# A change to a kernel

A Trainium2 kernel in Tile for eight cores. Each change is traced through the code before it is run; then its result is given, and at the end why.

## The inputs

From the reference program:

~~~python
kernel_name = 'mk_decoder_preln_d1_seqx_r8_5a46d4'
~~~

The reference program's inputs, by name, type and shape, before any split over the cores:

~~~text
x: bfloat16 [32, 128, 128]
ctx_1024: bfloat16 [32, 128, 128]
L0_attn_W_attn: bfloat16 [384, 128]
L0_attn_b_attn: bfloat16 [384]
L0_attn_W_proj: bfloat16 [128, 128]
L0_attn_b_proj: bfloat16 [128]
L0_xattn_Wk: bfloat16 [128, 128]
L0_xattn_Wv: bfloat16 [128, 128]
L0_xattn_bv: bfloat16 [128]
L0_xattn_Wq: bfloat16 [128, 128]
L0_xattn_bq: bfloat16 [128]
L0_xattn_Wo: bfloat16 [128, 128]
L0_xattn_bo: bfloat16 [128]
L0_ffn_router_w: bfloat16 [8, 128]
L0_ffn_w_gate: bfloat16 [8, 128, 256]
L0_ffn_w_up: bfloat16 [8, 128, 256]
L0_ffn_w_down: bfloat16 [8, 256, 128]
L0_ffn_sw_gate: bfloat16 [128, 256]
L0_ffn_sw_up: bfloat16 [128, 256]
L0_ffn_sw_down: bfloat16 [256, 128]
L0_ffn_gate_w: bfloat16 [1, 128]
~~~

## The kernel

This version passes the check below.

~~~python
import numpy as np
from contextlib import ExitStack
import concourse.bass as bass
import concourse.tile as tile
from concourse import mybir
from concourse.kernels.custom_comms.mesh import tile_mesh_allgather_device
F32 = mybir.dt.float32
I32 = mybir.dt.int32
BF = mybir.dt.bfloat16
FH = mybir.dt.float16
ALU = mybir.AluOpType
ACT = mybir.ActivationFunctionType
AX = mybir.AxisListType
ENG = mybir.EngineType
B, T, C, NH, HD, E, F = 4, 128, 128, 16, 8, 8, 256
G, GB = 2, 2
GT = GB * T
SC1 = float(1.0 / np.sqrt(HD))
SC2 = float(1.0 / np.sqrt(C))
LATE_ROUTER = 7000.0
BEFORE_SILU = 9000.0
RD_LO, RD_HI = 1e-30, 1e28
def input_shard_spec():
    s = (("core_a", "core_b", "hbm"), None, None)
    return {"x": s, "ctx_1024": s}
def _consts():
    d2 = np.arange(0, HD // 2, dtype=np.float32)
    theta = (1.0 / 10000.0 ** (2.0 * d2 / HD)).astype(np.float32)
    ang = np.einsum("n,d->nd", np.arange(1, T + 1, dtype=np.float32), theta)
    ang = np.concatenate([ang, ang], axis=-1)
    f = (np.cos(ang) + np.sin(ang)).astype(np.float32)
    frep = np.tile(f.T, (NH, 1)).astype(np.float32)
    perm = np.arange(T).reshape(T // 2, 2).T.reshape(-1)
    fq = np.zeros((128, 4, T), np.float32)
    for c in range(128):
        fq[c, (c % 32) // 8] = frep[c, perm]
    cf = np.concatenate([frep, fq.reshape(128, -1)], axis=1).astype(np.float32)
    sh = np.zeros((128, GB, 2, 128), np.float16)
    for b in range(GB):
        for j in range(2):
            for p in range(64):
                sh[64 * j + p, b, j, 64 * b + p] = 1.0
    return cf, sh.reshape(128, -1)
class Op:
    def __init__(self, eng, dur, fn, deps, uses):
        self.engs = eng if isinstance(eng, tuple) else (eng,)
        self.durs = dur if isinstance(dur, tuple) else (dur,)
        self.fns = fn if isinstance(fn, tuple) else (fn,)
        self.uses, self.deps = uses, list(dict.fromkeys(d for d in deps if d is not None))
        self.end = self.start = self.prio = None
        self.eng, self.dur, self.fn = self.engs[0], min(self.durs), self.fns[0]
class Psum:
    def __init__(self, pool, tag, shape, dt, name):
        self.args, self.tag, self.pool, self.t, self.users, self.held = (shape, dt, name), tag, pool, None, [], False
        self.last = None
    def __getitem__(self, key):
        if self.t is None:
            shape, dt, name = self.args
            self.t = self.pool.tile(shape, dt, name=name, tag=self.tag)
        return self.t[key]
class Plan:
    HOP = {"PE": 197.0, "ACT": 155.0, "DVE": 165.0, "POOL": 170.0, "DMA": 0.0}
    SAME = {"PE": 3.0, "ACT": 143.0, "DVE": 127.0, "POOL": 130.0, "DMA": 0.0}
    LOOK = 30.0
    SPARE = 1.5
    WARM_AT = 1500.0
    def __init__(self, slots):
        self.ops, self.slots = [], slots
        self.warm_end = self.warm_fn = None
    def op(self, eng, dur, fn, deps=(), uses=(), bias=0.0, after=0.0):
        o = Op(eng, dur, fn, list(deps), list(uses))
        o.bias, o.after, o.idx = bias, after, len(self.ops)
        for u in o.uses:
            u.users.append(o)
        self.ops.append(o)
        return o
    def order(self):
        ops = self.ops
        succ = {o: [] for o in ops}
        for o in ops:
            for d in o.deps:
                succ[d].append(o)
        def prio(o):
            if o.prio is None:
                o.prio = o.dur + max([self.HOP[o.eng] * 0.7 + prio(n) for n in succ[o]], default=0.0)
            return o.prio
        for o in ops:
            prio(o)
        free = {e: 0.0 for e in self.HOP}
        slot_free = {t: [0.0] * n for t, n in self.slots.items()}
        wait = {o: len(o.deps) for o in ops}
        ready, done, n_warm = [o for o in ops if not o.deps], [], 0
        if self.warm_end is not None:
            slot_free["d"].clear()
        while len(done) < len(ops) + n_warm:
            cands = {e: [] for e in free}
            for o in ready:
                t0 = o.after
                ok = True
                for u in o.uses:
                    if not u.held:
                        if not slot_free[u.tag]:
                            ok = False
                            break
                        t0 = max(t0, min(slot_free[u.tag]) + 200.0)
                if not ok:
                    continue
                opts = []
                banks = [u.last for u in o.uses if u.last is not None]
                for k, e in enumerate(o.engs):
                    t = max([t0, free[e]] + [d.end + (self.SAME[e] if d.eng == e else self.HOP[d.eng]) for d in o.deps]
                            + [d.end + (0.0 if d.eng == e else self.HOP[d.eng]) for d in banks])
                    opts.append((t + o.durs[k] + (self.SPARE * o.durs[k] if e == "DVE" else 0.0), t, k, e))
                end, t, k, e = min(opts)
                cands[e].append((t, o, k))
            best = None
            for e, cs in cands.items():
                if cs:
                    t0 = min(c[0] for c in cs)
                    t, o, k = max((c for c in cs if c[0] <= t0 + self.LOOK), key=lambda c: (c[1].prio + c[1].bias - c[0] + t0, -c[1].idx))
                    if best is None or t < best[0]:
                        best = (t, o, k)
            assert best is not None, "no instruction can be placed"
            t, o, k = best
            if o.engs[0] == "PE":
                if o is self.warm_end:
                    slot_free["d"].append(free["PE"])
                    self.warm_end = None
                while self.warm_end is not None:
                    start = max(free["PE"], self.WARM_AT)
                    w = Op("PE", 110.0 if start < 5000.0 else 70.0, self.warm_fn, [], [])
                    if start + w.dur + 60.0 > t:
                        break
                    w.start, w.end, w.idx = start, start + w.dur, -1
                    free["PE"] = w.end
                    done.append(w)
                    n_warm += 1
            o.eng, o.dur, o.fn = o.engs[k], o.durs[k], o.fns[k]
            o.start, o.end = t, t + o.dur
            if o.eng != "DMA":
                free[o.eng] = o.end
            for u in o.uses:
                u.last = o
                if not u.held:
                    u.held = True
                    slot_free[u.tag].remove(min(slot_free[u.tag]))
                if all(x.end is not None for x in u.users):
                    slot_free[u.tag].append(max(x.end for x in u.users))
            ready.remove(o)
            done.append(o)
            for n in succ[o]:
                wait[n] -= 1
                if wait[n] == 0:
                    ready.append(n)
        done.sort(key=lambda o: (o.start, o.idx))
        return done
def kernel(tc: tile.TileContext, ins: dict, outs: list) -> None:
    nc = tc.nc
    out = outs[0]
    cf_np, sh_np = _consts()
    cf_d = nc.inline_tensor(cf_np, name="const_f32")
    sh_d = nc.inline_tensor(sh_np, name="const_shift")
    V, S, PE, GP = nc.vector, nc.scalar, nc.tensor, nc.gpsimd
    with ExitStack() as es:
        P = es.enter_context(tc.tile_pool(name="persist", bufs=1))
        W = es.enter_context(tc.tile_pool(name="work", bufs=2))
        PM = es.enter_context(tc.psum_pool(name="ps_b", bufs=6))
        PA = es.enter_context(tc.psum_pool(name="ps_acc", bufs=1))
        PD = es.enter_context(tc.psum_pool(name="ps_warm", bufs=1))
        def load(eng, shape, dt, src, name):
            t = P.tile(shape, dt, name=name)
            eng.dma_start(out=t[:], in_=src)
            return t
        x_sb = P.tile([128, B, C], BF, name="x_sb")
        xv = ins["x"][:].rearrange("b t d -> t b d")
        nc.sync.dma_start(out=x_sb[:, 0:2, :], in_=xv[:, 0:2, :])
        wat = load(nc.scalar, [128, 3, C], BF, ins["L0_attn_W_attn"][:].rearrange("(g c) d -> c g d", g=3), "wat")
        S.preload_act_table_set("natural_log_exp_and_others")
        batt = load(nc.sync, [128, 3], BF, ins["L0_attn_b_attn"][:].rearrange("(g c) -> c g", g=3), "batt")
        ones = P.tile([128, 128], BF, name="ones")
        GP.memset(ones[:], 1.0)
        ih = P.tile([128, 128], FH, name="ih")
        ib = P.tile([128, 128], BF, name="ib")
        for dst in (ib, ih):
            GP.affine_select(out=dst[:], in_=ones[:], pattern=[[-1, 128]], compare_op=ALU.is_equal, fill=0.0,
                             base=0, channel_multiplier=1)
        cf = load(nc.sync, [128, 5 * T], F32, cf_d[:, :], "cf")
        nc.sync.dma_start(out=x_sb[:, 2:4, :], in_=xv[:, 2:4, :])
        ctx_sb = load(nc.gpsimd, [128, B, C], BF, ins["ctx_1024"][:].rearrange("b t d -> t b d"), "ctx_sb")
        wkx = load(nc.gpsimd, [128, C], BF, ins["L0_xattn_Wk"][:], "wkx")
        wqx = P.tile([128, C + 1], BF, name="wqx")
        nc.gpsimd.dma_start(out=wqx[:, 0:C], in_=ins["L0_xattn_Wq"][:])
        nc.sync.dma_start(out=wqx[:, C:C + 1], in_=ins["L0_xattn_bq"][:].unsqueeze(1))
        wox = load(nc.sync, [128, C], BF, ins["L0_xattn_Wo"][:], "wox")
        wvx = load(nc.sync, [128, C], BF, ins["L0_xattn_Wv"][:], "wvx")
        bvx = load(nc.sync, [128, 1], BF, ins["L0_xattn_bv"][:].unsqueeze(1), "bvx")
        wpr = load(nc.sync, [128, C], BF, ins["L0_attn_W_proj"][:], "wpr")
        borow = load(nc.sync, [1, C], BF, ins["L0_xattn_bo"][:].unsqueeze(0), "borow")
        bprow = load(nc.sync, [1, C], BF, ins["L0_attn_b_proj"][:].unsqueeze(0), "bprow")
        rw = P.tile([9, C], BF, name="rw")
        nc.sync.dma_start(out=rw[0:8, :], in_=ins["L0_ffn_router_w"][:])
        nc.sync.dma_start(out=rw[8:9, :], in_=ins["L0_ffn_gate_w"][:])
        wg = P.tile([128, 9, F], BF, name="wg")
        wu = P.tile([128, 9, F], BF, name="wu")
        wd = P.tile([128, 9, 2, C], BF, name="wd")
        nc.sync.dma_start(out=wg[:, 0:8, :], in_=ins["L0_ffn_w_gate"][:].rearrange("e d f -> d e f"))
        nc.sync.dma_start(out=wg[:, 8, :], in_=ins["L0_ffn_sw_gate"][:])
        nc.sync.dma_start(out=wu[:, 0:8, :], in_=ins["L0_ffn_w_up"][:].rearrange("e d f -> d e f"))
        nc.sync.dma_start(out=wu[:, 8, :], in_=ins["L0_ffn_sw_up"][:])
        nc.sync.dma_start(out=wd[:, 0:8, :, :], in_=ins["L0_ffn_w_down"][:].rearrange("e (k p) d -> p e k d", p=128))
        nc.sync.dma_start(out=wd[:, 8, :, :], in_=ins["L0_ffn_sw_down"][:].rearrange("(k p) d -> p k d", p=128))
        shf = load(nc.sync, [128, 2 * GB * C], FH, sh_d[:, :], "shf")
        pmat_t = P.tile([128, 2, T // 2], BF, name="pmat_t")
        GP.affine_select(out=pmat_t[:], in_=ones[:].rearrange("k (j p) -> k j p", j=2), pattern=[[-1, 2], [-2, T // 2]],
                         compare_op=ALU.is_equal, fill=0.0, base=0, channel_multiplier=1)
        tri_t = P.tile([128, 2, T // 2], BF, name="tri_t")
        GP.affine_select(out=tri_t[:], in_=ones[:].rearrange("k (j p) -> k j p", j=2), pattern=[[1, 2], [2, T // 2]],
                         compare_op=ALU.is_ge, fill=0.0, base=0, channel_multiplier=-1)
        pmat, tri = pmat_t[:].rearrange("k j p -> k (j p)"), tri_t[:].rearrange("k j p -> k (j p)")
        eps = P.tile([128, 1], F32, name="eps")
        V.memset(eps[:], 1e-5)
        vaug = P.tile([128, B, NH, HD + 1], FH, name="vaug")
        V.memset(vaug[:], 1.0)
        v2 = P.tile([128, B, C + 1], BF, name="v2")
        V.memset(v2[:], 1.0)
        onesb = ones
        frep, fq = cf[:, 0:T], cf[:, T:5 * T].rearrange("c (h t) -> c h t", h=4)
        def sb(shape, dt, name):
            return P.tile(shape, dt, name=name)
        def pm_(shape, dt, name):
            return Psum(PM, "b", shape, dt, name)
        PL = Plan({"b": 6, "y": 1, "d": 1})
        lean = [0.0]
        def op1(*a, **k):
            k["bias"] = k.get("bias", 0.0) + lean[0]
            return PL.op(*a, **k)
        op = op1
        dx = [op("DMA", 0, None, after=t) for t in (2450, 2450, 4600, 4600)]
        dwat = op("DMA", 0, None, after=3150)
        dcf = op("DMA", 0, None, after=4300)
        dctx = op("DMA", 0, None, after=5300)
        dw = op("DMA", 0, None, after=6300)
        drow = op("DMA", 0, None, after=7300)
        did = op("DMA", 0, None, after=3000)
        def norm(src, srcdep, dst, name, uses=(), eng="DVE", durs=(200, 223), newton=False):
            st, mv, rs = sb([128, 6], F32, "st" + name), sb([128, 2], F32, "mv" + name), sb([128, 1], F32, "rs" + name)
            a = op("DVE", durs[0], lambda: V.bn_stats(out=st[:], in_=src()), [srcdep], uses)
            m = a = op("DVE", 75, lambda: V.bn_aggr(out=mv[:], in_=st[:]), [a])
            if newton:
                ve, t = sb([128, 1], F32, "ve" + name), sb([128, 1], F32, "tn" + name)
                pl = lambda f, a: op("POOL", 148, f, [a], bias=-3000.0)
                a = pl(lambda: GP.tensor_scalar(out=ve[:], in0=mv[:, 1:2], scalar1=1e-5, scalar2=None, op0=ALU.add), a)
                a = pl(lambda: GP.tensor_scalar(out=rs[:].bitcast(I32), in0=ve[:].bitcast(I32), scalar1=-0.5, scalar2=1597463007.0,
                                                op0=ALU.mult, op1=ALU.add), a)
                for _ in range(3):
                    a = pl(lambda: GP.tensor_tensor(out=t[:], in0=rs[:], in1=rs[:], op=ALU.mult), a)
                    a = pl(lambda: GP.tensor_tensor(out=t[:], in0=t[:], in1=ve[:], op=ALU.mult), a)
                    a = pl(lambda: GP.tensor_scalar(out=t[:], in0=t[:], scalar1=-0.5, scalar2=1.5, op0=ALU.mult, op1=ALU.add), a)
                    a = pl(lambda: GP.tensor_tensor(out=rs[:], in0=rs[:], in1=t[:], op=ALU.mult), a)
            else:
                a = op("ACT", 188, lambda: S.activation(out=rs[:], in_=mv[:, 1:2], func=ACT.Ln, bias=eps[:]), [a])
                a = op("ACT", 94, lambda: S.activation(out=rs[:], in_=rs[:], func=ACT.Exp, scale=-0.5), [a])
                exps.append(a)
            E_ = V if eng == "DVE" else GP
            return op(eng, durs[1], lambda: E_.tensor_scalar(out=dst, in0=src(), scalar1=mv[:, 0:1], scalar2=rs[:], op0=ALU.subtract, op1=ALU.mult), [a, m], uses)
        def evac(dst, src, deps, uses, dur=(158, 131), **k):
            return op(("ACT", "DVE"), dur, (lambda: S.copy(out=dst, in_=src()), lambda: V.tensor_copy(out=dst, in_=src())), deps, uses, **k)
        def transp(dst, src, dep, name):
            tp = pm_([128, T], FH, "tp" + name)
            a = op("PE", 70, lambda: PE.transpose(tp[:], src, ih[:]), [dep, did], [tp])
            return evac(dst, lambda: tp[:], [a], [tp])
        exps, lates = [], []
        yb = [Psum(PA, "y", [128, NH, 16], F32, f"y{b}") for b in range(B)]
        wT_ps = pm_([128, 3, C], BF, "wT_ps")
        wT = sb([128, 4, C], BF, "wT")
        a = None
        for i in range(3):
            a = op("PE", 70, lambda i=i: PE.transpose(wT_ps[:, i, :], wat[:, i, :], ib[:]), [dwat, did], [wT_ps])
        owT = evac(wT[:, 0:3, :], lambda: wT_ps[:], [a], [wT_ps], (371, 460))
        qm, kT, xT = [sb([128, 4, T], FH, f"qm{b}") for b in range(B)], [sb([128, T], FH, f"kT{b}") for b in range(B)], [sb([128, T], FH, f"xT{b}") for b in range(B)]
        oq, ok_, ov_ = [None] * B, [None] * B, [None] * B
        def qkv(b):
            xn = sb([128, C], FH, f"xn1_{b}")
            pool = b >= 2
            a = norm(lambda: x_sb[:, b, :], dx[b], xn[:], f"a{b}", eng="POOL" if pool else "DVE", durs=(202, 763 if pool else 223))
            x_ = transp(xT[b][:], xn[:], a, f"a{b}")
            ps = pm_([128, 3, T], F32, f"qkv{b}")
            a = op("PE", 70, lambda: PE.matmul(ps[:, 1], lhsT=wT[:, 1, :], rhs=xT[b][:], start=True, stop=True), [x_, owT], [ps])
            a = op("PE", 70, lambda: PE.matmul(ps[:, 0], lhsT=wT[:, 0, :], rhs=xT[b][:].rearrange("c (p j) -> c j p", j=2), start=True, stop=True), [a], [ps])
            a = op("PE", 70, lambda: PE.matmul(ps[:, 2], lhsT=xT[b][:], rhs=wT[:, 2, :], start=True, stop=True), [a], [ps])
            ok_[b] = op("DVE", 263, lambda: V.scalar_tensor_tensor(out=kT[b][:], in0=ps[:, 1], scalar=batt[:, 1:2], in1=frep, op0=ALU.add, op1=ALU.mult), [a, dcf], [ps])
            oq[b] = op("DVE", 663, lambda: V.scalar_tensor_tensor(out=qm[b][:], in0=ps[:, 0].unsqueeze(1).to_broadcast([128, 4, T]), scalar=batt[:, 0:1], in1=fq,
                                                                  op0=ALU.add, op1=ALU.mult), [a, dcf], [ps])
            ov_[b] = evac(vaug[:, b, :, 0:HD], lambda: ps[:, 2].rearrange("k (h d) -> k h d", h=NH), [a], [ps], (158, 200))
        oav = [None] * B
        def attn(b):
            prev, spss, scores = [], [pm_([128, 4, T], F32, f"s{b}{j}") for j in range(4)], []
            for j0 in range(0, 4, 2):
                def score(j0=j0):
                    for j in (j0, j0 + 1):
                        PE.matmul(spss[j][:], lhsT=kT[b][32 * j:32 * j + 32, :], rhs=qm[b][32 * j:32 * j + 32, :, :], start=True, stop=True)
                scores += [op("PE", 260, score, [oq[b], ok_[b]], spss[j0:j0 + 2])] * 2
            for j in range(4):
                sps = spss[j]
                pt, pm = sb([128, 4, T], BF, f"pt{b}{j}"), sb([128, 4, T], BF, f"pm{b}{j}")
                a = op("ACT", 478, lambda sps=sps, pt=pt: S.activation(out=pt[:], in_=sps[:], func=ACT.Exp, scale=SC1), [scores[j]], [sps])
                exps.append(a)
                a = op(("POOL", "DVE"), (607, 335), (
                    lambda pt=pt, pm=pm: GP.affine_select(
                        out=pm[:].rearrange("k h (j p) -> k h j p", j=2), in_=pt[:].rearrange("k h (j p) -> k h j p", j=2),
                        pattern=[[0, 4], [1, 2], [2, T // 2]], compare_op=ALU.is_ge, fill=0.0, base=0, channel_multiplier=-1),
                    lambda pt=pt, pm=pm: V.tensor_tensor(out=pm[:], in0=pt[:], in1=tri.unsqueeze(1).to_broadcast([128, 4, T]), op=ALU.mult)), [a])
                def av(j=j, pm=pm):
                    for hh in range(4):
                        h = j * 4 + hh
                        PE.matmul(yb[b][:, h, 0:HD + 1], lhsT=pm[:, hh, :], rhs=vaug[:, b, h, :], start=True, stop=True)
                prev.append(op("PE", 110, av, [a, ov_[b]], [yb[b]]))
            oav[b] = prev
        bp4, mb, kpT = sb([1, C], BF, "bp4"), sb([128, 2 * C + 1], BF, "mb"), sb([128, B, T], FH, "kpT")
        ctxT, bk, rwT, bo = sb([128, B + 1, T], BF, "ctxT"), sb([128, B], F32, "bk"), sb([128, 9], BF, "rwT"), sb([128, C], F32, "bo")
        def prep():
            r = {}
            wps = pm_([128, C], BF, "wps")
            a = op("PE", 70, lambda: PE.transpose(wps[:], wpr[:], ib[:]), [dw], [wps])
            r["wp"] = a = evac(wT[:, 3, :], lambda: wps[:], [a], [wps])
            bps = pm_([1, C], F32, "bps")
            a = op("PE", 70, lambda: PE.matmul(bps[:], lhsT=batt[:, 2:3], rhs=wT[:, 3, :], start=True, stop=False), [a], [bps])
            a = op("PE", 70, lambda: PE.matmul(bps[:], lhsT=ones[0:1, 0:1], rhs=bprow[:], start=False, stop=True), [a, drow], [bps])
            r["bp"] = evac(bp4[:], lambda: bps[:], [a], [bps], (158, 198))
            ctp = pm_([128, B + 1, T], BF, "ctp")
            def tps():
                for b in range(B):
                    PE.transpose(ctp[:, b, :], ctx_sb[:, b, :], ib[:])
                PE.transpose(ctp[:, B, :], wox[:], ib[:])
            a = op("PE", 320, tps, [dctx, dw], [ctp])
            oc = evac(ctxT[:], lambda: ctp[:], [a], [ctp], (584, 750))
            mps = pm_([128, 2 * C + 1], F32, "mps")
            a = op("PE", 70, lambda: PE.matmul(mps[:, 0:C + 1], lhsT=wkx[:], rhs=wqx[:], start=True, stop=True), [dw], [mps])
            a = op("PE", 70, lambda: PE.matmul(mps[:, C + 1:2 * C + 1], lhsT=wvx[:], rhs=ctxT[:, B, :], start=True, stop=True), [oc, a], [mps])
            om = evac(mb[:], lambda: mps[:], [a], [mps], (290, 332))
            b2s = pm_([128, C], F32, "b2s")
            a = op("PE", 70, lambda: PE.matmul(b2s[:], lhsT=bvx[:].to_broadcast([128, 128]), rhs=ctxT[:, B, :], start=True, stop=False), [oc], [b2s])
            a = op("PE", 70, lambda: PE.matmul(b2s[:], lhsT=ones[0:1, :], rhs=borow[:], start=False, stop=True), [a, drow], [b2s])
            ob = evac(bo[:], lambda: b2s[:], [a], [b2s], (158, 198))
            kps = pm_([128, B, T], F32, "kps")
            a = op("PE", 240, lambda: PE.matmul(kps[:], lhsT=mb[:, 0:C], rhs=ctxT[:, 0:B, :], start=True, stop=True), [om], [kps])
            r["k"] = evac(kpT[:], lambda: kps[:], [a], [kps], (478, 602))
            v2ps = pm_([128, B, C], F32, "v2ps")
            def vm():
                for b in range(B):
                    PE.matmul(v2ps[:, b, :], lhsT=ctxT[:, b, :], rhs=mb[:, C + 1:2 * C + 1], start=True, stop=True)
            a = op("PE", 240, vm, [om], [v2ps])
            r["v"] = op("DVE", 602, lambda: V.tensor_tensor(out=v2[:, :, 0:C], in0=v2ps[:], in1=bo[:].unsqueeze(1).to_broadcast([128, B, C]), op=ALU.add), [a, ob], [v2ps])
            bkps = pm_([128, B + 8], F32, "bkps")
            def bm():
                for b in range(B):
                    PE.matmul(bkps[:, b:b + 1], lhsT=ctxT[:, b, :], rhs=mb[:, C:C + 1], start=True, stop=True)
            a = op("PE", 110, bm, [om], [bkps])
            r["bk"] = op("DVE", 69, lambda: V.tensor_scalar(out=bk[:], in0=bkps[:, 0:B], scalar1=SC2, scalar2=None, op0=ALU.mult), [a], [bkps])
            rwp = pm_([128, 16], BF, "rwp")
            a = op("PE", 91, lambda: PE.transpose(rwp[:, 0:9], rw[:], ib[0:9, 0:9]), [drow], [rwp])
            r["rw"] = op("DVE", 69, lambda: V.tensor_copy(out=rwT[:], in_=rwp[:, 0:9]), [a], [rwp])
            return r
        x2 = [sb([128, C], F32, f"x2_{b}") for b in range(B)]
        x2h = [sb([128, C], FH, f"x2h_{b}") for b in range(B)]
        xn3 = [sb([128, C], FH, f"xn3_{b}") for b in range(B)]
        n3T = [sb([128, GB, T], FH, f"n3T_{g}") for g in range(G)]
        D = [sb([128, 9, T], FH, f"D_{b}") for b in range(B)]
        rds = [sb([128, GB, NH + 1], F32, f"rds_{g}") for g in range(G)]
        ch = [{} for _ in range(B)]
        y_, yT_, x1_, xn2_, n2T_, p2_, cw_ = ([sb([128] + sh, dt, f"{n}{b}") for b in range(B)] for n, sh, dt in (
            ("y", [NH, HD], FH), ("yT", [T], FH), ("x1", [C], F32), ("xn2", [C], FH), ("n2T", [T], FH), ("p2", [T], BF), ("cw", [9], FH)))
        mx_, nm_, ez_, dn_, kp_, tl_, gt_ = ([sb([128, w], F32, f"{n}{b}") for b in range(B)] for n, w in (
            ("mx", 8), ("nm", 1), ("ez", 9), ("dn", 2), ("keep", 8), ("tl", 8), ("gt", 1)))
        def chain(b, r):
            g, i, late, c = b // GB, b % GB, b >= GB, ch[b]
            y, yT, x1, xn2, n2T, p2, cw = y_[b], yT_[b], x1_[b], xn2_[b], n2T_[b], p2_[b], cw_[b]
            mx, nm, ez, dn, keep, tl, gt = mx_[b], nm_[b], ez_[b], dn_[b], kp_[b], tl_[b], gt_[b]
            rd = rds[g][:, i, 0:NH]
            a = op("DVE", 165, lambda: V.reciprocal(out=rd, in_=yb[b][:, :, HD]), oav[b], [yb[b]])
            a = op("DVE", 202, lambda: V.tensor_tensor(out=y[:], in0=yb[b][:, :, 0:HD], in1=rd.unsqueeze(2).to_broadcast([128, NH, HD]), op=ALU.mult), [a], [yb[b]])
            x1p = pm_([128, C], F32, f"x1p{b}")
            t = transp(yT[:], y[:].rearrange("q h d -> q (h d)"), a, f"y{b}")
            def res():
                PE.matmul(x1p[:], lhsT=pmat, rhs=x_sb[:, b, :], start=True, stop=False)
                PE.matmul(x1p[:], lhsT=ones[0:1, 0:T], rhs=bp4[:], start=False, stop=False)
            a = op("PE", 125, res, [a, r["bp"]], [x1p])
            a = op("PE", 70, lambda: PE.matmul(x1p[:], lhsT=yT[:], rhs=wT[:, 3, :], start=False, stop=True), [t, a], [x1p])
            n = norm(lambda: x1p[:], a, xn2[:], f"b{b}", [x1p], durs=(198, 319))
            ox1 = evac(x1[:], lambda: x1p[:], [a], [x1p], (158, 198))
            a = transp(n2T[:], xn2[:], n, f"b{b}")
            s2 = pm_([128, T], F32, f"s2_{b}")
            a = op("PE", 70, lambda: PE.matmul(s2[:], lhsT=kpT[:, b, :], rhs=n2T[:], start=True, stop=True), [a, r["k"]], [s2])
            a = op("ACT", 251, lambda: S.activation(out=p2[:], in_=s2[:], func=ACT.Exp, bias=bk[:, b:b + 1], scale=SC2), [a, r["bk"]], [s2])
            exps.append(a)
            o2 = pm_([128, C + 1], F32, f"o2_{b}")
            a = op("PE", 70, lambda: PE.matmul(o2[:], lhsT=p2[:], rhs=v2[:, b, :], start=True, stop=True), [a, r["v"]], [o2])
            rd2 = rds[g][:, i, NH:NH + 1]
            c["rd"] = a = op("DVE", 71, lambda: V.reciprocal(out=rd2, in_=o2[:, C:C + 1]), [a], [o2])
            a = op("DVE", 263, lambda: V.scalar_tensor_tensor(out=x2[b][:], in0=o2[:, 0:C], scalar=rd2, in1=x1[:], op0=ALU.mult, op1=ALU.add), [a, ox1], [o2])
            lean[0] += LATE_ROUTER if late else 0.0
            c["x2h"] = op(("POOL", "ACT"), (230, 170), (lambda: GP.tensor_copy(out=x2h[b][:], in_=x2[b][:]), lambda: S.copy(out=x2h[b][:], in_=x2[b][:])), [a])
            c["xn3"] = a = norm(lambda: x2[b][:], a, xn3[b][:], f"c{b}", durs=(202, 256), newton=b == 3)
            c["n3T"] = a = transp(n3T[g][:, i, :], xn3[b][:], a, f"c{b}")
            lg = pm_([128, 16], F32, f"lg{b}")
            l = op("PE", 20, lambda: PE.matmul(lg[:, 0:9], lhsT=n3T[g][:, i, :], rhs=rwT[:], start=True, stop=True), [a, r["rw"]], [lg])
            m = op("DVE", 73, lambda: V.max(out=mx[:], in_=lg[:, 0:8]), [l], [lg])
            if late:
                a = op("DVE", 70, lambda: V.tensor_scalar(out=nm[:], in0=mx[:, 0:1], scalar1=-0.5, scalar2=None, op0=ALU.mult), [m])
                h = op("ACT", 60, lambda: S.activation(out=gt[:], in_=lg[:, 8:9], func=ACT.Tanh, scale=0.5), [l], [lg])
                a = op("ACT", 151, lambda: S.activation(out=tl[:], in_=lg[:, 0:8], func=ACT.Tanh, scale=0.5, bias=nm[:]), [a], [lg])
                lates.extend([h, a])
                k = op("DVE", 70, lambda: V.tensor_scalar(out=keep[:], in0=tl[:], scalar1=-1.0, scalar2=1.0, op0=ALU.mult, op1=ALU.add), [a])
                k = op("DVE", 75, lambda: V.reciprocal(out=keep[:], in_=keep[:]), [k])
                a = op("DVE", 75, lambda: V.scalar_tensor_tensor(out=ez[:, 0:8], in0=tl[:], scalar=1.0, in1=keep[:], op0=ALU.add, op1=ALU.mult), [k])
                h = op("DVE", 70, lambda: V.tensor_scalar(out=cw[:, 8:9], in0=gt[:], scalar1=0.5, scalar2=0.5, op0=ALU.mult, op1=ALU.add), [h])
            else:
                a = op("DVE", 70, lambda: V.tensor_scalar(out=nm[:], in0=mx[:, 0:1], scalar1=-1.0, scalar2=None, op0=ALU.mult), [m])
                h = op("ACT", 60, lambda: S.activation(out=ez[:, 8:9], in_=lg[:, 8:9], func=ACT.Exp, scale=-1.0), [l], [lg])
                a = op("ACT", 151, lambda: S.activation(out=ez[:, 0:8], in_=lg[:, 0:8], func=ACT.Exp, bias=nm[:]), [a], [lg])
                exps.extend([h, a])
                h = op("DVE", 69, lambda: V.tensor_scalar(out=dn[:, 1:2], in0=ez[:, 8:9], scalar1=1.0, scalar2=None, op0=ALU.add), [h])
                h = op("DVE", 75, lambda: V.reciprocal(out=gt[:], in_=dn[:, 1:2]), [h])
                h = op("DVE", 69, lambda: V.tensor_copy(out=cw[:, 8:9], in_=gt[:]), [h])
            s = op("DVE", 77, lambda: V.tensor_reduce(out=dn[:, 0:1], in_=ez[:, 0:8], axis=AX.X, op=ALU.add), [a])
            k = op("DVE", 138, lambda: V.scalar_tensor_tensor(out=keep[:], in0=lg[:, 0:8], scalar=mx[:, 1:2], in1=ez[:, 0:8], op0=ALU.is_ge, op1=ALU.mult), [a], [lg])
            s = op("DVE", 75, lambda: V.reciprocal(out=dn[:, 0:1], in_=dn[:, 0:1]), [s])
            a = op("DVE", 100, lambda: V.tensor_scalar(out=cw[:, 0:8], in0=keep[:], scalar1=dn[:, 0:1], scalar2=None, op0=ALU.mult), [k, s])
            c["D"] = []
            for lo in range(0, 9, 2):
                hi = min(lo + 2, 9)
                def dv(lo=lo, hi=hi):
                    for e in range(lo, hi):
                        V.tensor_scalar(out=D[b][:, e, :], in0=ih[:], scalar1=cw[:, e:e + 1], scalar2=None, op0=ALU.mult)
                c["D"].append(op(("POOL", "DVE"), (351 if hi - lo == 2 else 220, 163 * (hi - lo)), (lambda lo=lo, hi=hi: GP.affine_select(
                    out=D[b][:, lo:hi, :], in_=cw[:, lo:hi].unsqueeze(2).to_broadcast([128, hi - lo, T]), pattern=[[0, hi - lo], [-1, T]],
                    compare_op=ALU.is_equal, fill=0.0, base=0, channel_multiplier=1), dv), [a, h]))
        def ffn_parts(g, accv, n3, x3, Dv):
            def res():
                for b in range(GB):
                    for j in range(2):
                        PE.matmul(accv[:, j, :], lhsT=shf[:, (2 * b + j) * 128:(2 * b + j + 1) * 128], rhs=x2h[g * GB + b][:],
                                  start=(b == 0 and j == 0), stop=False, skip_group_check=True)
            def gate(e, gp):
                for k in range(2):
                    PE.matmul(gp[:, k, :], lhsT=wg[:, e, k * 128:(k + 1) * 128], rhs=n3T[g][:].rearrange("c b (j p) -> c j b p", j=2), start=True, stop=True)
            def xp(e0, ne, xps):
                for b in range(GB):
                    PE.matmul(xps[:, 0:ne, b, :], lhsT=xn3[g * GB + b][:], rhs=D[g * GB + b][:, e0:e0 + ne, :], start=True, stop=True)
            def upm(e, i, up, xc):
                for k in range(2):
                    PE.matmul(up[:, k, :], lhsT=wu[:, e, k * 128:(k + 1) * 128], rhs=xc[:, i, :].rearrange("c (b j p) -> c j b p", b=GB, j=2), start=True, stop=True)
            def down(e, hT):
                for j in range(2):
                    for k in range(2):
                        PE.matmul(accv[:, j, :], lhsT=hT[:, k, 128 * j:128 * j + 128], rhs=wd[:, e, k, :], start=False, stop=(e == 8 and k == 1), skip_group_check=True)
            return res, gate, xp, upm, down
        acc = [Psum(*((PA, "y"), (PD, "d"))[g], [128, 2, C], F32, f"acc{g}") for g in range(G)]
        sg = [[sb([128, 2, GT], BF, f"sg{g}{e}") for e in range(9)] for g in range(G)]
        hT = [[sb([128, 2, GT], BF, f"hT{g}{e}") for e in range(9)] for g in range(G)]
        xc = [[sb([128, 2, GT], FH, f"xc{g}{p}") for p in range(5)] for g in range(G)]
        osg = [[None] * 9 for _ in range(G)]
        table, down_, first_gate = [], [None] * G, []
        def gates(g, es):
            _, gate, _, _, _ = ffn_parts(g, acc[g], None, None, None)
            deps = [ch[g * GB + b].get("n3T") for b in range(GB)] if op is op1 else []
            for e in es:
                gp = Psum(PM, "b", [128, 2, GT], F32, f"gp{g}{e}")
                a = op("PE", 270, lambda e=e, gp=gp: gate(e, gp), deps + (table if g or e > 1 else []), [gp])
                first_gate.append(a)
                osg[g][e] = op("ACT", 478, lambda e=e, gp=gp: S.activation(out=sg[g][e][:], in_=gp[:], func=ACT.Silu), [a] + table, [gp])
        def experts(g):
            res, _, xp, upm, down = ffn_parts(g, acc[g], None, None, None)
            first = op is op1
            cs = [ch[g * GB + b] for b in range(GB)]
            last = op("PE", 270, res, [c["x2h"] for c in cs] if first else [], [acc[g]])
            for e0 in range(0, 9, 2):
                ne = min(2, 9 - e0)
                xps = pm_([128, 2, GB, T], F32, f"xps{g}{e0}")
                a = op("PE", 270, lambda e0=e0, ne=ne, xps=xps: xp(e0, ne, xps),
                       [c["D"][e0 // 2] for c in cs] + [c["xn3"] for c in cs] if first else [], [xps])
                x_ = evac(xc[g][e0 // 2][:, 0:ne], lambda ne=ne, xps=xps: xps[:, 0:ne].rearrange("p e b t -> p e (b t)"), [a], [xps], (478, 602) if ne == 2 else (291, 335))
                for i in range(ne):
                    e = e0 + i
                    up = pm_([128, 2, GT], F32, f"up{g}{e}")
                    a = op("PE", 270, lambda e=e, i=i, up=up: upm(e, i, up, xc[g][e // 2]), [x_] + (table if g or e else []), [up])
                    a = op("DVE", 602, lambda e=e, up=up: V.tensor_tensor(out=hT[g][e][:], in0=up[:], in1=sg[g][e][:], op=ALU.mult), [a, osg[g][e]], [up])
                    last = op("PE", 270, lambda e=e: down(e, hT[g][e]), [a, last], [acc[g]])
            down_[g] = last
        flm, fle, fli = sb([128, 2], F32, "flm"), sb([128, 8, 2], F32, "fle"), sb([1, 1], I32, "fli")
        def flags():
            n = GB * (NH + 1)
            ok, okb = sb([128, G, n], F32, "ok"), sb([128, G, n], BF, "okb")
            lo = {"bias": -3e4}
            a = op("POOL", 60, lambda: GP.memset(flm[:], 0.0), **lo)
            last = []
            for g in range(G):
                dv = rds[g][:].rearrange("p b n -> p (b n)")
                a = op("DVE", 86, lambda g=g, dv=dv: V.tensor_scalar(out=ok[:, g], in0=dv, scalar1=RD_LO, scalar2=None, op0=ALU.is_ge), [ch[g * GB + b]["rd"] for b in range(GB)], **lo)
                last.append(op("DVE", 104, lambda g=g, dv=dv: V.scalar_tensor_tensor(out=okb[:, g], in0=dv, scalar=RD_HI, in1=ok[:, g], op0=ALU.is_le, op1=ALU.mult), [a], **lo))
            cnt = pm_([128, G * n], F32, "cnt")
            a = op("PE", 60, lambda: PE.matmul(cnt[:], lhsT=ones[:], rhs=okb[:].rearrange("p g n -> p (g n)"), start=True, stop=True), last, [cnt], **lo)
            a = op("DVE", 130, lambda: V.tensor_reduce(out=flm[:, 0:1], in_=cnt[:], axis=AX.X, op=ALU.add), [a], [cnt], **lo)
            return op("POOL", 100, lambda: tile_mesh_allgather_device(tc, fle[:], flm[:], "R p f -> S p R f", replica_groups=[list(range(8))]), [a] + [d for c in ch for d in c["D"] + [c["x2h"]]])
        def flag_read():
            tot = sb([1, 1], F32, "tot")
            V.tensor_reduce(out=tot[:], in_=fle[0:1, :, 0], axis=AX.X, op=ALU.add)
            V.tensor_scalar(out=fli[:], in0=tot[:], scalar1=8.0 * 128 * G * GB * (NH + 1) - 0.5, scalar2=None, op0=ALU.is_lt)
        def exact_group(g):
            for b in range(g * GB, g * GB + GB):
                yx = PM.tile([128, NH, 16], F32, name="yx", tag="b")
                tps = PM.tile([128, T], BF, name="tps", tag="b")
                PE.transpose(tps[:], tri, ib[:])
                neg = W.tile([128, T], F32, name="neg", tag="neg")
                V.tensor_scalar(out=neg[:], in0=tps[:], scalar1=-1.0, scalar2=1e30, op0=ALU.add, op1=ALU.mult)
                for j in range(4):
                    sps = PM.tile([128, 4, T], F32, name="spx", tag="b")
                    for h in range(4):
                        PE.matmul(sps[:, h, :], lhsT=qm[b][32 * j:32 * j + 32, h, :], rhs=kT[b][32 * j:32 * j + 32, :], start=True, stop=True)
                    sm = W.tile([128, 4, T], F32, name="sm", tag="sm", bufs=1)
                    V.tensor_tensor(out=sm[:], in0=sps[:], in1=neg[:].unsqueeze(1).to_broadcast([128, 4, T]), op=ALU.add)
                    mxx = W.tile([128, 4], F32, name="mxx", tag="mxx")
                    V.tensor_reduce(out=mxx[:], in_=sm[:], axis=AX.X, op=ALU.max)
                    V.tensor_tensor(out=sm[:], in0=sm[:], in1=mxx[:].unsqueeze(2).to_broadcast([128, 4, T]), op=ALU.subtract)
                    pt = W.tile([128, 4, T], BF, name="ptx", tag="ptx")
                    S.activation(out=pt[:], in_=sm[:], func=ACT.Exp, scale=SC1)
                    tpx = PM.tile([128, 4, T], BF, name="tpx", tag="b")
                    for hh in range(4):
                        PE.transpose(tpx[:, hh, :], pt[:, hh, :], ib[:])
                    pm = W.tile([128, 4, T], BF, name="pmx", tag="pmx")
                    V.tensor_copy(out=pm[:], in_=tpx[:])
                    for hh in range(4):
                        h = j * 4 + hh
                        PE.matmul(yx[:, h, 0:HD + 1], lhsT=pm[:, hh, :], rhs=vaug[:, b, h, :], start=True, stop=True)
                i = b % GB
                rd = W.tile([128, NH], F32, name="rd", tag="rd")
                V.reciprocal(out=rd[:], in_=yx[:, :, HD])
                V.tensor_tensor(out=y_[b][:], in0=yx[:, :, 0:HD], in1=rd[:].unsqueeze(2).to_broadcast([128, NH, HD]), op=ALU.mult)
                def tr(dst, src):
                    tp = PM.tile([128, T], FH, name="tpe", tag="b")
                    PE.transpose(tp[:], src, ih[:])
                    V.tensor_copy(out=dst, in_=tp[:])
                def nrm(dst, src):
                    st, mv, rs = (W.tile([128, w], F32, name="e" + n, tag="e" + n) for n, w in (("st", 6), ("mv", 2), ("rs", 1)))
                    V.bn_stats(out=st[:], in_=src)
                    V.bn_aggr(out=mv[:], in_=st[:])
                    S.activation(out=rs[:], in_=mv[:, 1:2], func=ACT.Ln, bias=eps[:])
                    S.activation(out=rs[:], in_=rs[:], func=ACT.Exp, scale=-0.5)
                    V.tensor_scalar(out=dst, in0=src, scalar1=mv[:, 0:1], scalar2=rs[:], op0=ALU.subtract, op1=ALU.mult)
                tr(yT_[b][:], y_[b][:].rearrange("q h d -> q (h d)"))
                x1p = PM.tile([128, C], F32, name="x1pe", tag="b")
                PE.matmul(x1p[:], lhsT=pmat, rhs=x_sb[:, b, :], start=True, stop=False)
                PE.matmul(x1p[:], lhsT=ones[0:1, 0:T], rhs=bp4[:], start=False, stop=False)
                PE.matmul(x1p[:], lhsT=yT_[b][:], rhs=wT[:, 3, :], start=False, stop=True)
                nrm(xn2_[b][:], x1p[:])
                S.copy(out=x1_[b][:], in_=x1p[:])
                tr(n2T_[b][:], xn2_[b][:])
                s2 = PM.tile([128, T], F32, name="s2e", tag="b")
                PE.matmul(s2[:], lhsT=n2T_[b][:], rhs=kpT[:, b, :], start=True, stop=False)
                PE.matmul(s2[:], lhsT=mb[:, C:C + 1].to_broadcast([128, T]), rhs=ctxT[:, b, :], start=False, stop=True)
                m2 = W.tile([128, 1], F32, name="m2", tag="m2")
                V.tensor_reduce(out=m2[:], in_=s2[:], axis=AX.X, op=ALU.max)
                V.tensor_scalar(out=m2[:], in0=m2[:], scalar1=-SC2, scalar2=None, op0=ALU.mult)
                pq = W.tile([128, T], BF, name="pq", tag="pq")
                S.activation(out=pq[:], in_=s2[:], func=ACT.Exp, bias=m2[:], scale=SC2)
                pqT = PM.tile([128, T], BF, name="pqT", tag="b")
                PE.transpose(pqT[:], pq[:], ib[:])
                V.tensor_copy(out=p2_[b][:], in_=pqT[:])
                o2 = PM.tile([128, C + 1], F32, name="o2e", tag="b")
                PE.matmul(o2[:], lhsT=p2_[b][:], rhs=v2[:, b, :], start=True, stop=True)
                rd2 = W.tile([128, 1], F32, name="rd2", tag="rd2")
                V.reciprocal(out=rd2[:], in_=o2[:, C:C + 1])
                V.scalar_tensor_tensor(out=x2[b][:], in0=o2[:, 0:C], scalar=rd2[:], in1=x1_[b][:], op0=ALU.mult, op1=ALU.add)
                V.tensor_copy(out=x2h[b][:], in_=x2[b][:])
                nrm(xn3[b][:], x2[b][:])
                tr(n3T[g][:, i, :], xn3[b][:])
                lg = PM.tile([128, 16], F32, name="lge", tag="b")
                mx, nm, ez, dn, keep, cw = mx_[b], nm_[b], ez_[b], dn_[b], kp_[b], cw_[b]
                PE.matmul(lg[:, 0:9], lhsT=n3T[g][:, i, :], rhs=rwT[:], start=True, stop=True)
                V.max(out=mx[:], in_=lg[:, 0:8])
                V.tensor_scalar(out=nm[:], in0=mx[:, 0:1], scalar1=-1.0, scalar2=None, op0=ALU.mult)
                S.activation(out=ez[:, 0:8], in_=lg[:, 0:8], func=ACT.Exp, bias=nm[:])
                S.activation(out=ez[:, 8:9], in_=lg[:, 8:9], func=ACT.Exp, scale=-1.0)
                V.tensor_scalar(out=dn[:, 1:2], in0=ez[:, 8:9], scalar1=1.0, scalar2=None, op0=ALU.add)
                V.tensor_reduce(out=dn[:, 0:1], in_=ez[:, 0:8], axis=AX.X, op=ALU.add)
                V.reciprocal(out=dn[:], in_=dn[:])
                V.scalar_tensor_tensor(out=keep[:], in0=lg[:, 0:8], scalar=mx[:, 1:2], in1=ez[:, 0:8], op0=ALU.is_ge, op1=ALU.mult)
                V.tensor_scalar(out=cw[:, 0:8], in0=keep[:], scalar1=dn[:, 0:1], scalar2=None, op0=ALU.mult)
                V.tensor_copy(out=cw[:, 8:9], in_=dn[:, 1:2])
                for e in range(9):
                    V.tensor_scalar(out=D[b][:, e, :], in0=ih[:], scalar1=cw[:, e:e + 1], scalar2=None, op0=ALU.mult)
            res, gate, xp, upm, down = ffn_parts(g, acc[g], None, None, None)
            res()
            for e in range(9):
                gp = PM.tile([128, 2, GT], F32, name="gpe", tag="b")
                gate(e, gp)
                sge = W.tile([128, 2, GT], BF, name="sge", tag="sge")
                S.activation(out=sge[:], in_=gp[:], func=ACT.Silu)
                xps = PM.tile([128, 2, GB, T], F32, name="xpe", tag="b")
                xp(e, 1, xps)
                xce = W.tile([128, 1, GT], FH, name="xce", tag="xce")
                V.tensor_copy(out=xce[:], in_=xps[:, 0:1].rearrange("p e b t -> p e (b t)"))
                up = PM.tile([128, 2, GT], F32, name="upe", tag="b")
                upm(e, 0, up, xce)
                he = W.tile([128, 2, GT], BF, name="he", tag="he")
                V.tensor_tensor(out=he[:], in0=up[:], in1=sge[:], op=ALU.mult)
                down(e, he)
        mine = [sb([128, 2, C], BF, f"mine{g}") for g in range(G)]
        every = [sb([128, 8, GT], BF, f"every{g}") for g in range(G)]
        def send(g):
            tile_mesh_allgather_device(tc, every[g][:], mine[g][:].rearrange("p j d -> p (j d)"), "R p f -> S p R f", replica_groups=[list(range(8))])
            ov = out[:].rearrange("(r g b) t d -> g r (b t d)", r=8, g=G)[g].rearrange("r (p f) -> p r f", p=128)
            for i, eng in enumerate((nc.sync, nc.sync if g == 0 else nc.scalar)):
                eng.dma_start(out=ov[:, 4 * i:4 * i + 4, :], in_=every[g][:, 4 * i:4 * i + 4, :])
        for b in range(B):
            lean[0] = 600.0 * (B - 1 - b)
            qkv(b)
            attn(b)
        lean[0] = 5000.0
        r = prep()
        for b in range(B):
            lean[0] = 600.0 * (B - 1 - b)
            chain(b, r)
        lean[0] = 0.0
        table.append(op("ACT", 1283, lambda: S.preload_act_table_set("silu_and_others"), exps))
        for o in lates:
            o.deps.append(table[0])
        early, todo = set(), list(exps)
        while todo:
            o = todo.pop()
            if o not in early:
                early.add(o)
                o.bias += BEFORE_SILU
                todo += o.deps
        lean[0] = 6000.0
        gates(0, range(9))
        experts(0)
        lean[0] = 0.0
        gates(1, range(9))
        experts(1)
        exch = [flags()]
        d = op("DVE", 335, lambda: V.tensor_copy(out=mine[0][:], in_=acc[0][:]), [down_[0]], [acc[0]], bias=1e5)
        exch.append(op("POOL", 100, lambda: send(0), [d, exch[0]]))
        d = [op("DVE", 200, lambda: V.tensor_copy(out=mine[1][:, 0, :], in_=acc[1][:, 0, :]), [down_[1]], [acc[1]]),
             op("ACT", 200, lambda: S.copy(out=mine[1][:, 1, :], in_=acc[1][:, 1, :]), [down_[1]], [acc[1]])]
        exch.append(op("POOL", 100, lambda: send(1), d + [exch[1]]))
        wps_ = PD.tile([128, 128], F32, name="warm", tag="d")
        PL.warm_fn = lambda: PE.matmul(wps_[:], lhsT=ones[:], rhs=ones[:], start=True, stop=True)
        PL.warm_end = first_gate[0]
        seq = PL.order()
        cut = seq.index(exch[0])
        assert all(o.eng != "POOL" or o in exch for o in seq[cut:])
        with tc.manual_schedule(engines={ENG.PE, ENG.Activation, ENG.DVE, ENG.Pool}):
            for o in seq[:cut]:
                if o.fn is not None:
                    o.fn()
        with tc.manual_schedule(engines={ENG.PE, ENG.Activation, ENG.DVE}):
            for o in seq[cut:]:
                if o.fn is not None:
                    o.fn()
        flag_read()
        bad = nc.values_load(fli[:], engines=[ENG.PE, ENG.Activation, ENG.DVE, ENG.Pool, ENG.SP])
        with tc.If(bad > 0, preferred_fallthrough_block=False):
            for g in range(G):
                exact_group(g)
                V.tensor_copy(out=mine[g][:], in_=acc[g][:])
                send(g)
~~~

## The check

Each version is built for the chip and then run in the instruction-level simulator with its race detector on. The run must end, and the outputs must be finite and agree with the reference within bounds. A version can fail by a data race, a semaphore race, a deadlock, NaN or inf, wrong values, a read of memory that it has not written, or a refusal by the build. The simulator fills memory that was never written with NaN and refuses most reads of bytes that still belong to an earlier tile. Tile gives a tile its slot at its first write; tiles of one tag take their slots in the order in which the code first writes them, while other ready work may be reordered; a deadlock over slots is found when the kernel is built. The race detector takes semaphore waits and drains, with what follows from them, as order. Queue order serves between TensorE's matmuls and transposes, except in the row-tile case below; on another engine it does not order a compute instruction's write after an earlier compute instruction's read, whatever the distance. It also counts as data races, when nothing orders them, two engines on one PSUM bank and 32-partition quadrant, reads included; two matmuls from different row tiles of one tiling mode into one bank and quadrant; and two Pool instructions in which different Q7 cores both read or both write the same 16 partitions, the cores being counted from each operand's start partition. A wait on an engine's compute instruction covers its earlier compute instructions. Most reads of SBUF or PSUM bytes last written under another tensor's name are refused, padding included.

## Change 1, to the kernel above

~~~diff
--- before.py
+++ after.py
@@ -439,7 +439,7 @@
             def res():
                 for b in range(GB):
                     for j in range(2):
-                        PE.matmul(accv[:, j, :], lhsT=shf[:, (2 * b + j) * 128:(2 * b + j + 1) * 128], rhs=x2h[g * GB + b][:],
+                        PE.matmul(accv[j][:, j, :], lhsT=shf[:, (2 * b + j) * 128:(2 * b + j + 1) * 128], rhs=x2h[g * GB + b][:],
                                   start=(b == 0 and j == 0), stop=False, skip_group_check=True)
             def gate(e, gp):
                 for k in range(2):
@@ -450,12 +450,12 @@
             def upm(e, i, up, xc):
                 for k in range(2):
                     PE.matmul(up[:, k, :], lhsT=wu[:, e, k * 128:(k + 1) * 128], rhs=xc[:, i, :].rearrange("c (b j p) -> c j b p", b=GB, j=2), start=True, stop=True)
-            def down(e, hT):
-                for j in range(2):
+            def down(e, hT, js=(0, 1)):
+                for j in js:
                     for k in range(2):
-                        PE.matmul(accv[:, j, :], lhsT=hT[:, k, 128 * j:128 * j + 128], rhs=wd[:, e, k, :], start=False, stop=(e == 8 and k == 1), skip_group_check=True)
+                        PE.matmul(accv[j][:, j, :], lhsT=hT[:, k, 128 * j:128 * j + 128], rhs=wd[:, e, k, :], start=False, stop=(e == 8 and k == 1), skip_group_check=True)
             return res, gate, xp, upm, down
-        acc = [Psum(*((PA, "y"), (PD, "d"))[g], [128, 2, C], F32, f"acc{g}") for g in range(G)]
+        acc = [[Psum(PA, "y", [128, 2, C], F32, "acc0")] * 2, [Psum(PD, "d", [128, 2, C], F32, "acc10"), Psum(PA, "y", [128, 2, C], F32, "acc11")]]
         sg = [[sb([128, 2, GT], BF, f"sg{g}{e}") for e in range(9)] for g in range(G)]
         hT = [[sb([128, 2, GT], BF, f"hT{g}{e}") for e in range(9)] for g in range(G)]
         xc = [[sb([128, 2, GT], FH, f"xc{g}{p}") for p in range(5)] for g in range(G)]
@@ -473,7 +473,7 @@
             res, _, xp, upm, down = ffn_parts(g, acc[g], None, None, None)
             first = op is op1
             cs = [ch[g * GB + b] for b in range(GB)]
-            last = op("PE", 270, res, [c["x2h"] for c in cs] if first else [], [acc[g]])
+            last = op("PE", 270, res, [c["x2h"] for c in cs] if first else [], list(dict.fromkeys(acc[g])))
             for e0 in range(0, 9, 2):
                 ne = min(2, 9 - e0)
                 xps = pm_([128, 2, GB, T], F32, f"xps{g}{e0}")
@@ -485,8 +485,11 @@
                     up = pm_([128, 2, GT], F32, f"up{g}{e}")
                     a = op("PE", 270, lambda e=e, i=i, up=up: upm(e, i, up, xc[g][e // 2]), [x_] + (table if g or e else []), [up])
                     a = op("DVE", 602, lambda e=e, up=up: V.tensor_tensor(out=hT[g][e][:], in0=up[:], in1=sg[g][e][:], op=ALU.mult), [a, osg[g][e]], [up])
-                    last = op("PE", 270, lambda e=e: down(e, hT[g][e]), [a, last], [acc[g]])
-            down_[g] = last
+                    if g and e == 8:
+                        down_[g] = [op("PE", 135, lambda e=e, j=j: down(e, hT[g][e], (j,)), [a, last], [acc[g][j]]) for j in range(2)]
+                    else:
+                        last = op("PE", 270, lambda e=e: down(e, hT[g][e]), [a, last], list(dict.fromkeys(acc[g])))
+                        down_[g] = [last] * 2
         flm, fle, fli = sb([128, 2], F32, "flm"), sb([128, 8, 2], F32, "fle"), sb([1, 1], I32, "fli")
         def flags():
             n = GB * (NH + 1)
@@ -506,6 +509,7 @@
             tot = sb([1, 1], F32, "tot")
             V.tensor_reduce(out=tot[:], in_=fle[0:1, :, 0], axis=AX.X, op=ALU.add)
             V.tensor_scalar(out=fli[:], in0=tot[:], scalar1=8.0 * 128 * G * GB * (NH + 1) - 0.5, scalar2=None, op0=ALU.is_lt)
+        mine = [sb([128, 2, C], BF, f"mine{g}") for g in range(G)]
         def exact_group(g):
             for b in range(g * GB, g * GB + GB):
                 yx = PM.tile([128, NH, 16], F32, name="yx", tag="b")
@@ -589,7 +593,8 @@
                 V.tensor_copy(out=cw[:, 8:9], in_=dn[:, 1:2])
                 for e in range(9):
                     V.tensor_scalar(out=D[b][:, e, :], in0=ih[:], scalar1=cw[:, e:e + 1], scalar2=None, op0=ALU.mult)
-            res, gate, xp, upm, down = ffn_parts(g, acc[g], None, None, None)
+            accx = PM.tile([128, 2, C], F32, name="accx", tag="b")
+            res, gate, xp, upm, down = ffn_parts(g, [accx, accx], None, None, None)
             res()
             for e in range(9):
                 gp = PM.tile([128, 2, GT], F32, name="gpe", tag="b")
@@ -605,7 +610,7 @@
                 he = W.tile([128, 2, GT], BF, name="he", tag="he")
                 V.tensor_tensor(out=he[:], in0=up[:], in1=sge[:], op=ALU.mult)
                 down(e, he)
-        mine = [sb([128, 2, C], BF, f"mine{g}") for g in range(G)]
+            V.tensor_copy(out=mine[g][:], in_=accx[:])
         every = [sb([128, 8, GT], BF, f"every{g}") for g in range(G)]
         def send(g):
             tile_mesh_allgather_device(tc, every[g][:], mine[g][:].rearrange("p j d -> p (j d)"), "R p f -> S p R f", replica_groups=[list(range(8))])
@@ -639,10 +644,10 @@
         gates(1, range(9))
         experts(1)
         exch = [flags()]
-        d = op("DVE", 335, lambda: V.tensor_copy(out=mine[0][:], in_=acc[0][:]), [down_[0]], [acc[0]], bias=1e5)
+        d = op("DVE", 335, lambda: V.tensor_copy(out=mine[0][:], in_=acc[0][0][:]), down_[0], [acc[0][0]], bias=1e5)
         exch.append(op("POOL", 100, lambda: send(0), [d, exch[0]]))
-        d = [op("DVE", 200, lambda: V.tensor_copy(out=mine[1][:, 0, :], in_=acc[1][:, 0, :]), [down_[1]], [acc[1]]),
-             op("ACT", 200, lambda: S.copy(out=mine[1][:, 1, :], in_=acc[1][:, 1, :]), [down_[1]], [acc[1]])]
+        d = [op("ACT", 158, lambda: S.copy(out=mine[1][:, 0, :], in_=acc[1][0][:, 0, :]), [down_[1][0]], [acc[1][0]]),
+             op("DVE", 200, lambda: V.tensor_copy(out=mine[1][:, 1, :], in_=acc[1][1][:, 1, :]), [down_[1][1]], [acc[1][1]])]
         exch.append(op("POOL", 100, lambda: send(1), d + [exch[1]]))
         wps_ = PD.tile([128, 128], F32, name="warm", tag="d")
         PL.warm_fn = lambda: PE.matmul(wps_[:], lhsT=ones[:], rhs=ones[:], start=True, stop=True)
@@ -663,5 +668,4 @@
         with tc.If(bad > 0, preferred_fallthrough_block=False):
             for g in range(G):
                 exact_group(g)
-                V.tensor_copy(out=mine[g][:], in_=acc[g][:])
                 send(g)
~~~

### Trace

1. Hunks in order.
 - `res`: output becomes `accv[j][:, j, :]`; the start flag is unchanged.
 - `down`: gains `js`, indexes `accv[j]`.
 - `acc`: group 0 is one `Psum` listed twice (tag "y"); group 1 is `acc10` (tag "d") and `acc11` (tag "y").
 - `experts`: `uses` is deduplicated; for g=1, e=8 the last `down` splits into two ops; `down_[g]` becomes a list.
 - `mine` moves above `exact_group`.
 - `exact_group`: accumulates in a new tile `accx`, tag "b", and copies it to `mine[g]` at its end.
 - Final copies: DVE reads `acc[0][0]`; ACT reads `acc10` column block 0; DVE reads `acc11` block 1.
 - The `If` body loses its copy from `acc[g]`.

2. `res` and `down`, group 0. `acc[0]` holds the same object twice, so `accv[0]` and `accv[1]` name one tile of [128,2,128] fp32, 1 KiB in one 2 KiB bank. The matmuls run (b,j) = (0,0), (0,1), (1,0), (1,1). Only (0,0) has `start=(b == 0 and j == 0)` true. The Trainium skill's PSUM page states that a starting matmul clears the written bits of the whole 2 KiB bank over the quadrants it writes, without clearing data, and that a matmul without start overwrites where the bit is clear. So (0,1) overwrites columns 128..255, (1,0) and (1,1) add, and 9 experts' `down` add. Group 0 is correct, and it leaves the bits of columns 0..255 set.

3. `res`, group 1. Now `accv[0]` is `acc10` and `accv[1]` is `acc11`. They come from different pools, and two live tiles never share a bank. Matmul (0,0) starts in the "d" bank and clears only that bank. Matmul (0,1) goes to `acc11[:, 1, :]` with start False, as do (1,1) and all `down` matmuls for j=1. Does any matmul with start=True reach `acc11`? `res` is the only code with a start flag on `accv`, and j==0 never indexes `accv[1]`. `down` has `start=False` throughout. Nothing clears the bits for `acc11`.

4. What is in that bank? `PA` has `bufs=1`, tag "y", and successively holds `y0`..`y3`, `acc0`, `acc11`, each [128, 1 KiB] or [128,16,16] fp32. `res` of group 0 carries lean 6000 and the longer use chain, so the expected order puts `acc0` before `acc11`. At the release of `acc0`, bits of columns 128..255 are set in all four quadrants, and the bytes are group 0's finished j=1 sums. DVE's read into `mine[0]` changes no bits. The first `acc11` matmul therefore adds to `acc0[:, 1, :]`. Result: `mine[1][:, 1, :]` would hold group 0's half plus group 1's half.

5. Could another order save it? If `acc11` took the slot straight after a `yb` tile, the AV matmuls each use `start=True`, so the last one leaves bits set only on its own 9 columns. For h=15 those are 240..248, inside columns 128..255. `acc11` would still add stale attention sums on nine columns. No order gives a clean bank.

6. Does the addition show as wrong values or as a refused read? The addition consumes bytes last written as `acc0`. A near-memory accumulate is an effect of the matmul's output write, governed by written bits, and the matmul names `acc11` only as its destination. If the accumulate is also checked as an operand read, the refusal comes first. The printed lines do not settle which; `skip_group_check=True` does turn off the group check that might have objected. Finite wrong values is the direct reading: all addends are finite.

7. Slots in the plan. `res` of group 1 needs both "d" and "y". "d" is given back when `warm_end` is placed; "y" when the copy of `acc0` is placed, which depends only on `down_[0]`. Gates, `xps` and `up` of group 1 hold "b" slots only until their own evacuations, none of which wait on `res` of group 1. `Psum` has the default hash, so `dict.fromkeys` works. No cycle appears.

8. The split last `down`. For j=0 and j=1, each op depends on `[a, last]`, and `j=j` is bound. `down_[1]` ends as two ops. ACT reads `acc10` and DVE reads `acc11`, separate banks, so these two evacuations do not collide with each other or with the other half's last matmuls. ACT and DVE both may read PSUM and write bf16 SBUF.

9. `down_[0]` is passed as `deps` directly; it holds `[last] * 2`, and `Op` removes duplicates. `d` for group 0 remains a single op in `[d, exch[0]]`.

10. `accx` in `exact_group`. Tag "b" has 6 slots; `accx` lives across 9 trips of `gpe`, `xpe`, `upe`, so at most a few are live together. The similar `yx` already lives across six `spx`/`tpx` tiles. `[accx, accx]` is one bank, so its first matmul's start covers both halves. `mine` exists before use; `every` is untouched, and `send(g)` follows the copy.

11. Ranking. The missing start on the first `acc11` matmul is certain on every schedule and sits in the main path, not in the guarded `If`. No race or slot cycle was found ahead of it. The forecast is finite but wrong outputs for batches of group 1 in the j=1 half, with a refused read of the old tile's bytes as the second possibility.

Verdict before the run: it gives wrong values (chance of passing: 4 in 100).

### Result

The version read memory that it had not written, or went out of bounds.

~~~text
concourse.bass_interp.WorkerFailure: Worker process crashed during simulation: 1 (exit code 1), 2 (exit code 1), 4 (exit code 1), 6 (exit code 1), 8 (exit code 1)
Worker 1 raised RuntimeError: Attempt to read data for psum tensor acc11_1181 (id: 103) accessed memory that's potentially conflicting with
- acc0_843 (line 59, id: 57)
(The other workers' errors are in this exception's `raised`, and on stderr.)
~~~

## Trying a fix

Steps 3, 4 and 6 found this: `acc11_1181` (id 103) is first touched by a matmul without start, so its accumulate reads bytes of `acc0_843` (id 57, line 59). The repair gives each separate bank one start in `res`, while a shared bank keeps its single one.

~~~diff
--- before.py
+++ after.py
@@ -441,5 +441,5 @@
                     for j in range(2):
                         PE.matmul(accv[j][:, j, :], lhsT=shf[:, (2 * b + j) * 128:(2 * b + j + 1) * 128], rhs=x2h[g * GB + b][:],
-                                  start=(b == 0 and j == 0), stop=False, skip_group_check=True)
+                                  start=(b == 0 and (j == 0 or accv[1] is not accv[0])), stop=False, skip_group_check=True)
             def gate(e, gp):
                 for k in range(2):
~~~

For group 1 the matmul (0,1) now starts in the bank of `acc11`, clears its bits and overwrites block 1; the later ones add to fresh bytes. `acc[0]` and `[accx, accx]` hold one object twice and keep one start. The planned order and slots stay as they were in the version that built and ran. What remains is a fault behind the crash, perhaps in the split evacuation, but its two readers use separate banks. Chance of passing: 91 in 100.

The patched version passed the check.

The run confirms that one start per separate bank is enough for the check; the patched version was not run on a chip. The patch cures the fault: the first matmul into `acc11` now overwrites instead of adding to `acc0`'s bytes. It gives up nothing of the change and adds no wait. The result does not show whether the guarded `exact_group` ran.

## Why change 1 failed

The PSUM page gives the rule: a starting matmul clears the written bits of its own bank only, and a matmul without start adds wherever the bit is set. Before the change both halves of group 1 lay in one tile, so the one start covered them. By the same page a chip would be harmed: it would add group 0's sums to group 1's half, silently (not run).

The trace in hindsight. Steps 3 and 4 reached the cause. Step 6 went wrong: "Finite wrong values is the direct reading", after claiming "The printed lines do not settle which". It assumed that the refusal looks only at named operands. The check states that the simulator "refuses most reads of bytes that still belong to an earlier tile"; an add where the bit is set must read the old value. The refusal stops the run before any output is compared, so it precedes wrong values whenever both apply. Step 11 ranked them the other way round.

Step 5's column count is right: `yb[b][:, h, 0:HD + 1]` for h=15 covers 240..248, and each start clears the rest of the bank. Its "No order gives a clean bank" goes too far: were the `av` of j=0 or j=1 the last one before `acc11`, the bits left would be those of columns 48..56 or 112..120, outside 128..255. This did not matter here, since the message shows that `acc11` followed `acc0`.

To carry over. When one PSUM accumulator is split into two tiles in different banks, check that each bank gets its own starting matmul, or on trn2 that its region is set to zero first and no matmul there starts. Without either, a matmul on columns whose bits are still set adds to what the slot's previous tile left: a refused read in the simulator, and a stale sum on the chip.
